# A change to a kernel

A Trainium2 kernel in raw Bass. Each change is traced through the code before it is run; then its result is given, and at the end why.

## The inputs

From the reference program:

~~~python
kernel_name = 'mk_prb_d1_jaxref_r8_5d4ddb'
_drawn_inputs = setup_inputs
def setup_inputs(seed: int=0):
    np.random.seed(seed)
    _w = jnp.asarray
    def _L0_attn_setup():
        import jax, jax.numpy as jnp
        import numpy as np
        B, S, D = (2, 256, 128)
        H, DH = (16, 64)
        SCALE = DH ** (-0.5)
        key = jax.random.key(seed)
        ks = jax.random.split(key, 5)
        def w(k, shape):
            return jax.random.normal(k, shape, dtype=jnp.float32) * 0.02
        return {'x': jax.random.normal(ks[0], (B, S, D), dtype=jnp.float32), 'Wq': w(ks[1], (D, H * DH)), 'Wk': w(ks[2], (D, H * DH)), 'Wv': w(ks[3], (D, H * DH)), 'Wo': w(ks[4], (H * DH, D)), 'bo': jnp.zeros((D,), dtype=jnp.float32)}
    _L0_attn_in = _L0_attn_setup()
    def _L0_ffn_setup():
        import jax, jax.numpy as jnp
        import numpy as np
        B, T, D, E = (4, 128, 128, 8)
        HD = 4 * D
        key = jax.random.key(seed)
        k1, k2, k3, k4 = jax.random.split(key, 4)
        std = 0.5 * D ** (-0.5)
        bound = 3.0 ** 0.5 * std
        x = jax.random.normal(k1, (B, T, D), dtype=jnp.float32)
        router_w = jax.random.normal(k2, (E, D), dtype=jnp.float32) * 0.02
        expert_fc = jax.random.uniform(k3, (E, D, HD), dtype=jnp.float32, minval=-bound, maxval=bound)
        expert_proj = jax.random.normal(k4, (E, D, HD), dtype=jnp.float32) * 0.02
        return {'x': x, 'router_w': router_w, 'expert_fc': expert_fc, 'expert_proj': expert_proj}
    _L0_ffn_in = _L0_ffn_setup()
    _d = {'L0_attn_x': _L0_attn_in['x'], 'L0_attn_Wq': _L0_attn_in['Wq'], 'L0_attn_Wk': _L0_attn_in['Wk'], 'L0_attn_Wv': _L0_attn_in['Wv'], 'L0_attn_Wo': _L0_attn_in['Wo'], 'L0_attn_bo': _L0_attn_in['bo'], 'L0_ffn_router_w': _L0_ffn_in['router_w'], 'L0_ffn_expert_fc': _L0_ffn_in['expert_fc'], 'L0_ffn_expert_proj': _L0_ffn_in['expert_proj']}
    _x0 = _d['L0_attn_x']
    _d['L0_attn_x'] = jax.random.normal(jax.random.fold_in(jax.random.key(seed), 1), (1, 2048, 128), dtype=_x0.dtype)
    del _x0
    return _d
def setup_inputs(seed=0):
    import zlib
    import numpy as np
    out = dict(_drawn_inputs(seed))
    spreads = {'L0_attn_bo': (0.0, 0.316)}
    factors = {'L0_attn_Wq': 8.0, 'L0_attn_Wk': 8.0, 'L0_attn_Wv': 8.0, 'L0_attn_Wo': 8.0}
    for name, (base, spread) in spreads.items():
        noise = np.random.default_rng([zlib.crc32(name.encode()), seed]).standard_normal(out[name].shape)
        drawn = base * np.exp(spread * noise) if base else spread * noise
        out[name] = jnp.asarray(drawn.astype(out[name].dtype))
    for name, factor in factors.items():
        out[name] = (out[name] * factor).astype(out[name].dtype)
    return out
~~~

## The kernel

This version passes the check below. Parts that the changes do not touch are left out, as marked.

~~~python
from contextlib import ExitStack
import numpy as np
import concourse.bass as bass
from concourse import mybir
F32 = mybir.dt.float32
F32R = mybir.dt.float32r
U32 = mybir.dt.uint32
I32 = mybir.dt.int32
ALU = mybir.AluOpType
ACT = mybir.ActivationFunctionType
AX = mybir.AxisListType
S, D, H, DH = 2048, 128, 16, 64
E, HD = 8, 512
P = 128
NT = S // P
QB = 512
JB = S // QB
TB = QB // P
PAIRS = H // 2
NB = PAIRS * JB
NC = HD // P
SCALE = DH ** -0.5
EPS = 1e-5
class Lin:
    def __init__(self, off, coef=0, i=None):
        self.off, self.coef, self.i = off, (coef if i is not None else 0), i
    def __add__(self, k):
        return Lin(self.off + k, self.coef, self.i)
    def __sub__(self, k):
        return self + (-k)
    def __floordiv__(self, k):
        assert self.coef % k == 0
        return Lin(self.off // k, self.coef // k, self.i)
    def __mod__(self, k):
        assert self.coef % k == 0
        return self.off % k
    def place(self, a, r=0):
        v = a * self.off + r
        return v if self.i is None else self.i * (a * self.coef) + v
    def times(self, a, r=0):
        assert self.i is None or a * self.off + r >= 1
        return self.place(a, r)
def wait(eng, sem, value):
    if isinstance(value, int) and value <= 0:
        return
    eng.wait_ge(sem, value)
# ... lines 47 to 49 left out
UNITS = 16
RING = 4
AT_DEN, AT_KV, AT_Q, AT_WO, AT_NM, AT_T = 2, (4, 10), 6, 8, 12, 13
# ... lines 53 to 59 left out
def layer(nc, x, wq, wk, wv, wo, bo, router_wT, fc, projT, out):
    with ExitStack() as ctx:
        def sb(name, shape, dt=F32):
            return ctx.enter_context(nc.sbuf_tensor(name, shape, dt))
        def sem(name):
            return ctx.enter_context(nc.semaphore(name))
        def bank(name, n=1):
            return ctx.enter_context(nc.psum_tensor(name, [P, n * QB], F32))
        Y = sb("Y", [P, NT, D])
        xT, xhi, xlo = sb("xT", [P, S]), sb("xhi", [P, S], F32R), sb("xlo", [P, S], F32R)
        ident, ones = sb("ident", [P, P]), sb("ones", [P, P])
        own = [slice(0, DH), slice(DH, P)]
        other = [slice(DH, P), slice(0, DH)]
        maxrow = [slice(DH, DH + 1), slice(0, 1)]
        K1, K2 = ([[sb(f"{n}_{k}{h}", [P, S], F32R) for h in range(2)] for k in range(2)] for n in ("K1", "K2"))
        Q1, Q2 = ([[sb(f"{n}_{k}{h}", [P, QB], F32R) for h in range(2)] for k in range(JB)] for n in ("Q1", "Q2"))
        V = [sb(f"V{k}", [P, NT, P]) for k in range(2)]
        qhi, qlo, khi, klo = (sb(n, [P, QB], F32R) for n in ("qhi", "qlo", "khi", "klo"))
        wraw = [sb(f"wraw{k}", [P, 3, P]) for k in range(2)]
        whi = [sb(f"whi{k}", [P, 2, P], F32R) for k in range(2)]
        wlo = [sb(f"wlo{k}", [P, 2, P], F32R) for k in range(2)]
        wo_s = [sb(f"wo{k}", [P, D]) for k in range(2)]
# ... lines 82 to 88 stand in the diff
        top, slot = sb("top", [P, NT]), sb("slot", [P, NT], U32)
        tiles_of, end, start_ = (sb(n_, [P, E]) for n_ in ("tiles_of", "end", "start"))
        past, owner, owner_i = sb("past", [P, TILES, E]), sb("owner", [P, TILES]), sb("owner_i", [P, TILES], I32)
        before_p, gate = sb("before_p", [P, P]), sb("gate", [P, E, NT])
        falling, tokens_in, tile_no, one_e = (
            sb(n_, [P, k]) for n_, k in (("falling", E), ("tokens_in", NT), ("tile_no", TILES), ("one_e", E)))
        tok, tokT, w1, w2 = sb("tok", [P, D]), sb("tokT", [P, P]), sb("w1", [P, HD]), sb("w2", [P, NC, D])
        up, hid, res = sb("up", [P, NC * P]), sb("hid", [P, NC * P]), sb("res", [P, D])
        sorted_x = nc.dram_tensor("sorted_x", (TILES * P, D), F32, kind="Internal").ap()
        sorted_y = nc.dram_tensor("sorted_y", (TILES * P, D), F32, kind="Internal").ap()
        osb, rd, on = sb("osb", [P, QB]), sb("rd", [P, QB]), sb("on", [P, QB])
        mx, nm = sb("mx", [P, 2, UNITS]), sb("nm", [P, 2, UNITS // 2])
        mrow = sb("mrow", [UNITS // 2, P], F32R)
        MB = [bank(f"MB{k}", 2) for k in range(2)]
        SB = [bank(f"SB{h}") for h in range(2)]
        OB, XB = bank("OB"), bank("XB")
        t_s, t_m, t_pv, t_q, t_k, t_v, t_den, t_wo, t_nm = (
            sem(f"t_{n}") for n in ("s", "m", "pv", "q", "k", "v", "den", "wo", "nm"))
        a_e, a_o, a_q, a_k, a_w, a_v, a_nm = (sem(f"a_{n}") for n in ("e", "o", "q", "k", "w", "v", "nm"))
        v_m, v_nm, v_q, v_k, v_w, v_a, v_rd, v_y = (
# ... lines 109 to 116 stand in the diff
            sem(n_) for n_ in ("d_tile", "t_tok", "t_up", "t_down", "a_tok", "a_up", "a_res", "g_hid", "d_res", "d_back", "v_back"))
        d_q, d_nm = ([sem(f"d_{n}{k}") for k in range(JB)] for n in ("q", "nm"))
        d_k, d_w, d_wo = ([sem(f"d_{n}{k}") for k in range(2)] for n in ("k", "w", "wo"))
        d_out = sem("d_out")
        QD, KD = 6 * 16, 6 * 16
        def unit(n, kt):
            g = UNITS + kt + LEAD
            return n + g // UNITS, g % UNITS
        def added(n, kt):
            return n.times(NT - 1, max(kt, 1))
        def kv_jobs(n):
            j = n % JB
            return [("k" if j < 2 else "v", n // JB + 1, 2 * (j % 2) + c) for c in range(2)]
        def schedule(eng, first, block, last):
            first()
            block(Lin(0))
            with eng.Fori(0, TURNS) as i:
                for b in range(1, LOOP + 1):
                    block(Lin(b, LOOP, i))
            for n in range(1 + LOOP * TURNS, NB):
                block(Lin(n))
            last()
        def before(n, limit):
            return n.i is not None or n.off < limit
        def q_ready(eng, m):
# ... lines 142 to 147 stand in the diff
            return a[:, j * TB:(j + 1) * TB, :]
        def over(a, n):
            return a.unsqueeze(2).to_broadcast([P, a.shape[1], n])
        def under(a, n):
            return a.unsqueeze(1).to_broadcast([P, n, a.shape[1]])
        def has_tile(n):
            return n.i is not None or 0 < n.off <= TILES
        with nc.Block() as block:
            @block.sync
            def _(sp):
                def load_w(pair):
                    k, cols = pair % 2, bass.ds(address(sp, pair.place(P)), P)
                    wait(sp, t_v, pair.times(JB, -JB))
                    for n, w in enumerate((wq, wk, wv)):
                        sp.dma_start(wraw[k][:, n, :], w[:, cols]).then_inc(d_w[k], 16)
                def load_wo(pair):
                    rows = bass.ds(address(sp, pair.place(P)), P)
                    if pair.i is not None or pair.off:
                        wait(sp, t_wo, pair.times(JB, 1 - JB))
                    sp.dma_start(wo_s[pair % 2][:, :], wo[rows, :]).then_inc(d_wo[pair % 2], 16)
                def copy(dst, src, s):
                    sp.dma_start(dst.bitcast(F32), src.bitcast(F32)).then_inc(s, 16)
                def spread_q(m):
                    k = m % JB
                    wait(sp, v_q, m.times(1, 1))
                    for h in range(2):
                        copy(Q1[k][h][own[h], :], qhi[own[h], :], d_q[k])
                        copy(Q2[k][h][own[h], :], qhi[own[h], :], d_q[k])
                        copy(Q1[k][h][other[h], :], qlo[own[h], :], d_q[k])
                def spread_k(pair, c):
                    k, q = pair % 2, slice(c * QB, (c + 1) * QB)
                    wait(sp, v_k, pair.times(JB, c + 1))
                    for h in range(2):
# ... lines 181 to 186 stand in the diff
                    wait(sp, g_c, 1)
                    for h in range(2):
                        copy(Q2[k][h][maxrow[h], :], mrow[h * TB:(h + 1) * TB, :], d_nm[k])
                def load_tile(r):
                    e = sp.value_load(owner_i[0:1, bass.ds(r.place(1), 1)], min_val=0, max_val=E - 1)
                    sp.dma_start(tok[:, :], sorted_x[bass.ds(r.place(P), P), :]).then_inc(d_tile, 16)
                    sp.dma_start(w1[:, :], fc[bass.ds(e, 1), :, :].rearrange("e d h -> d (e h)")).then_inc(d_tile, 16)
                    sp.dma_start(w2[:, :, :], projT[bass.ds(e, 1), :, :].rearrange("e (c p) d -> p (e c) d", p=P))\
                      .then_inc(d_tile, 16)
                def store_tile(r):
                    wait(sp, a_res, r.times(1, 1))
                    sp.dma_start(sorted_y[bass.ds(r.place(P), P), :], res[:, :]).then_inc(d_res, 16)
                def first():
                    xv = x.rearrange("o (t p) d -> p (o t) d", p=P)
                    for j in range(JB):
                        sp.dma_start(chunk(Y, j), chunk(xv, j)).then_inc(d_x[j], 16)
# ... lines 203 to 215 stand in the diff
                    pair = n // JB
                    if has_tile(n):
# ... lines 218 to 234 stand in the diff
                        place_max(n + 1)
                def last():
                    ov = out.rearrange("o (t p) d -> p (o t) d", p=P)
                    for j in range(JB):
                        sp.wait_ge(v_y, NB - JB + j + 1)
                        sp.dma_start(ov[:, j * TB:(j + 1) * TB, :], Y[:, j * TB:(j + 1) * TB, :]).then_inc(d_out, 16)
                    sp.wait_ge(d_out, 16 * JB)
                schedule(sp, first, one, last)
            @block.gpsimd
            def _(pool):
                def add(n, kt):
# ... lines 246 to 252 left out
                    pool.tensor_tensor(a[:, :], src[:, :], EX[1][kt % RING][:, :], ALU.add).then_inc(g_a, 1)
                def normalise(n):
                    wait(pool, v_rd, n.times(1, 1))
                    wait(pool, a_o, n.times(1, 1))
                    pool.tensor_tensor(on[:, :], osb[:, :], rd[:, :], ALU.mult).then_inc(g_on, 1)
                def square(r):
                    wait(pool, a_up, r.times(1, 1))
                    pool.tensor_tensor(hid[:, :], up[:, :], up[:, :], ALU.mult).then_inc(g_hid, 1)
                def indexed(k):
                    return bass.IndirectOffsetOnAxis(ap=slot[:, k:k + 1], axis=0)
                def sort_tokens(ks):
                    pool.wait_ge(v_slot, 1)
                    pool.wait_ge(d_res, 16)
                    for k in ks:
                        pool.indirect_dma_start(sorted_x, indexed(k), xn[:, k, :], None).then_inc(d_sort, 16)
                def fetch_results(ks):
                    pool.wait_ge(d_res, 16 * (TILES + 1))
                    pool.wait_ge(t_pv, NT * (NB - JB))
                    for k in ks:
                        pool.indirect_dma_start(V[0][:, k, :], None, sorted_y, indexed(k)).then_inc(d_back, 16)
                def first():
                    pool.memset(res[:, :], 0.0).then_inc(g_i, 1)
                    pool.memset(eps[:, :], EPS).then_inc(g_i, 1)
                    pool.memset(ident[:, :], 0.0).then_inc(g_i, 1)
                    pool.wait_ge(g_i, 3)
                    pool.affine_select(out=ident[:, :], in_=ident[:, :], compare_op=ALU.not_equal, fill=1.0,
                                       base=0, pattern=[[-1, P]], channel_multiplier=1).then_inc(g_i, 1)
                    pool.memset(ones[:, :], 1.0).then_inc(g_i, 1)
                    pool.wait_ge(g_i, 5)
# ... lines 282 to 286 left out
                    for a, n, step, base in ((falling, E, -1, E), (tokens_in, NT, P, 0), (tile_no, TILES, 1, 0)):
                        ins = pool.iota(a[:, :], [[step, n]], base=base, channel_multiplier=0,
                                        allow_small_or_imprecise_dtypes=True)
                    ins.then_inc(g_i, 1)
                    pool.wait_ge(g_i, 6)
                    ins = []
                    for h in range(2):
                        for k in range(2):
                            pool.memset(K2[k][h][other[h], :].bitcast(F32), 0.0)
                        for k in range(JB):
                            ins.append(pool.memset(Q2[k][h][other[h], :].bitcast(F32), 0.0))
                    ins[-1].then_inc(g_c, 1)
                    pool.wait_ge(g_c, 1)
                    for h in range(2):
                        for k in range(2):
                            ins = pool.memset(K2[k][h][maxrow[h], :].bitcast(F32), 1.0)
                    ins.then_inc(g_c, 1)
# ... lines 304 to 310 stand in the diff
                        add(n, kt)
                        if kt == 5 and not (n.i is None and n.off == 0):
                            normalise(n - 1)
                        if kt == AT_UP + 1 and has_tile(n):
                            square(n - 1)
                        if kt >= 8 and n.i is None and n.off == 0:
                            sort_tokens((2 * kt - NT, 2 * kt - NT + 1))
                        if n.i is None and n.off == NB - JB:
                            fetch_results((kt,) if kt > 1 else (0, 1))
                schedule(pool, first, one, lambda: normalise(Lin(NB - 1)))
            @block.scalar
            def _(act):
                def exps(n, kt):
                    for h in range(2):
# ... lines 325 to 329 left out
                        act.activation(EX[h][kt % RING][:, :], SB[h][:, :], ACT.Exp).then_inc(a_e, 1)
                def split_w(pair):
                    k = pair % 2
                    wait(act, d_w[k], (pair // 2).times(48, 48))
                    wait(act, t_q, pair.times(JB, -JB))
                    act.activation(whi[k][:, :, :], wraw[k][:, 0:2, :], ACT.Copy).then_inc(a_w, 1)
                def high_q(m, XB=XB):
                    wait(act, t_q, m.times(1, 1))
                    if before(m, 1) and m.i is None:
                        pass
                    else:
                        q_ready(act, m - 1)
                    act.activation(qhi[:, :], XB[:, :], ACT.Copy, scale=SCALE).then_inc(a_q, 1)
                def kv(kind, pair, c, XB=XB):
                    if kind == "k":
                        wait(act, t_k, pair.times(JB, c + 1))
                        if c:
                            wait(act, d_k[pair % 2], (pair // 2).times(JB * KD, c * KD))
                        elif not (pair.i is None and pair.off == 0):
                            k_ready(act, pair - 1)
                        act.activation(khi[:, :], XB[:, :], ACT.Copy).then_inc(a_k, 1)
                    else:
                        wait(act, t_v, pair.times(JB, c + 1))
                        wait(act, t_pv, pair.times(NT * JB, 1 - NT * JB))
                        act.activation(V[pair % 2][:, c * TB:(c + 1) * TB, :].rearrange("p t d -> p (t d)"), XB[:, :],
                                       ACT.Copy).then_inc(a_v, 1)
                def max_rows(m):
                    wait(act, t_nm, m.times(1, 1))
                    if not (m.i is None and m.off == 0):
                        old = m - 1
                        wait(act, d_nm[old % JB], (old // JB).times(32, 32))
                    act.activation(mrow[:, :], XB[0:UNITS // 2, 0:P], ACT.Copy).then_inc(a_nm, 1)
                def take_o(n):
# ... lines 363 to 381 stand in the diff
                def rectify(r):
                    wait(act, t_up, r.times(1, 1))
                    act.activation(up[:, :], XB[:, :], ACT.Relu).then_inc(a_up, 1)
                def take_result(r):
                    wait(act, t_down, r.times(1, 1))
# ... lines 387 to 401 stand in the diff
                            if kind == "v":
                                kv("v", Lin(0), c)
                            else:
                                high_q(Lin(c))
                    max_rows(Lin(0))
                def one(n):
                    for kt in range(NT):
# ... lines 409 to 416 left out
                        if kt == 0 and not (n.i is None and n.off == 0):
                            take_o(n - 1)
                        if kt == 1 and n % JB == 0 and before(n, NB - JB):
                            split_w(n // JB + 1)
                        if kt in AT_KV and before(n, NB - JB):
                            kv(*kv_jobs(n)[AT_KV.index(kt)])
                        if kt == AT_Q and before(n, NB - 3):
                            high_q(n + 3)
                        if kt == AT_T and before(n, NB - 1):
                            max_rows(n + 1)
# ... lines 427 to 435 stand in the diff
                    dve.tensor_reduce(nm[:, m % 2, :], mx[:, m % 2, :].rearrange("p (a b) -> p a b", b=2), AX.X,
                                      ALU.max, negate=True).then_inc(v_nm, 1)
                def add(n, kt):
                    a = acc[0][n % 2]
                    wait(dve, a_e, n.times(2 * NT, 2 * kt + 1))
                    if kt == 1:
                        src = EX[0][0]
                    else:
                        wait(dve, v_a, n.times(NT - 1, kt - 1))
                        src = a
                    dve.tensor_tensor(a[:, :], src[:, :], EX[0][kt % RING][:, :], ALU.add).then_inc(v_a, 1)
                def low_w(pair):
# ... lines 448 to 472 stand in the diff
                    ins.then_inc(v_r, 1)
                    dve.wait_ge(v_r, routed[0])
                def choose():
                    logit = XB[:, 0:NT * E].rearrange("p (t e) -> p e t", e=E)
                    by_tile = logit.rearrange("p e t -> p t e")
                    dve.wait_ge(t_lg, 1)
                    dve.wait_ge(g_i, 6)
                    step(dve.tensor_reduce(top[:, :], by_tile, AX.X, ALU.max))
                    step(dve.tensor_tensor(pick[:, :, :], logit, under(top[:, :], E), ALU.is_equal))
                    step(dve.tensor_tensor(pick[:, :, :], pick[:, :, :], over(falling[:, :], NT), ALU.mult))
                    step(dve.tensor_reduce(top[:, :], pick[:, :, :].rearrange("p e t -> p t e"), AX.X, ALU.max))
# ... lines 484 to 507 left out
                def take_back(j):
                    dve.wait_ge(d_back, 16 * NT)
                    dve.wait_ge(v_y, NB - JB)
                    dve.tensor_tensor(chunk(Y, j), chunk(Y, j), chunk(V[0], j), ALU.add).then_inc(v_back, 1)
                def low_q(m, XB=XB):
                    wait(dve, a_q, m.times(1, 1))
                    dve.scalar_tensor_tensor(out=qlo[:, :], in0=XB[:, :], scalar=SCALE, in1=qhi[:, :],
                                             op0=ALU.mult, op1=ALU.subtract).then_inc(v_q, 1)
                def low_k(pair, c, XB=XB):
                    wait(dve, a_k, pair.times(JB, c + 1))
                    dve.tensor_tensor(klo[:, :], XB[:, :], khi[:, :], ALU.subtract).then_inc(v_k, 1)
                def invert(n):
                    wait(dve, t_den, n.times(1, 1))
                    dve.reciprocal(rd[:, :], XB[:, :]).then_inc(v_rd, 1)
                def sum_up(n):
                    wait(dve, t_wo, n.times(1, 1))
                    if n.i is None and n.off == NB - JB:
                        dve.wait_ge(v_back, JB)
# ... lines 526 to 545 stand in the diff
                    for u in range(LEAD - 1):
                        maxima(Lin(1), u)
                def one(n):
                    start = n.i is None and n.off == 0
                    for kt in range(NT):
                        m, u = unit(n, kt - 1)
                        if before(m, NB):
                            maxima(m, u)
                        if kt > 1:
                            add(n, kt - 1)
                        if kt == 0 and not start:
                            add(n - 1, NT - 1)
# ... lines 558 to 561 left out
                        if kt in AT_KV and before(n, NB - JB):
                            kind, pair, c = kv_jobs(n)[AT_KV.index(kt)]
# ... lines 564 to 573 left out
                        if kt == AT_WO:
                            if start:
                                dve.wait_ge(g_y, JB)
                            else:
                                sum_up(n - 1)
                        if kt == AT_NM and before(n, NB - 1):
                            minus_max(n + 1)
                def last():
                    add(Lin(NB - 1), NT - 1)
                    invert(Lin(NB - 1))
                    sum_up(Lin(NB - 1))
                schedule(dve, first, one, last)
            @block.tensor
            def _(pe):
                freed = [None]
                def take_spare(sem_, value):
                    if freed[0]:
# ... lines 591 to 601 stand in the diff
                    pe.wait_ge(d_c, 32)
                    for k in range(NT):
                        mm = pe.matmul(XB[:, k * E:(k + 1) * E], xT[:, k * P:(k + 1) * P], rw[:, :], start=True, stop=True)
                    mm.then_inc(t_lg, 1)
                def ranks():
                    take_spare(v_mask, 2)
                    pe.wait_ge(g_i, 6)
# ... lines 609 to 612 left out
                def turn_tokens(r):
                    take_spare(a_tok, r.times(1, 1))
                    wait(pe, d_tile, r.times(48, 48))
                    pe.transpose(XB[:, 0:P], tok[:, :], ident[:, :]).then_inc(t_tok, 1)
                def expert_up(r):
                    take_spare(a_up, r.times(1, 1))
                    wait(pe, a_tok, r.times(1, 1))
                    for c in range(NC):
                        mm = pe.matmul(XB[:, c * P:(c + 1) * P], w1[:, c * P:(c + 1) * P], tokT[:, :], start=True, stop=True)
                    mm.then_inc(t_up, 1)
                def expert_down(r):
                    take_spare(a_res, r.times(1, 1))
                    wait(pe, g_hid, r.times(1, 1))
                    for c in range(NC):
                        mm = pe.matmul(XB[:, 0:D], hid[:, c * P:(c + 1) * P], w2[:, c, :], start=(c == 0), stop=(c == NC - 1))
                    mm.then_inc(t_down, 1)
                def scores(n, kt):
                    par, k, keys = (n // JB) % 2, n % JB, slice(kt * P, (kt + 1) * P)
                    for h in range(2):
                        wait(pe, a_e, n.times(2 * NT, 2 * kt + h - 1))
                        if kt == 0:
                            q_ready(pe, n)
                        pe.matmul(SB[h][:, :], K1[par][h][:, keys], Q1[k][h][:, :], start=True, stop=False)
                        if kt == 0 and h == 0:
# ... lines 637 to 652 stand in the diff
                    wait(pe, a_e, n.times(2 * NT, 2 * kt + 2))
                    if kt == 0:
                        wait(pe, a_o, n.times(1))
                        wait(pe, a_v, (n // JB).times(JB, JB))
                    for h in range(2):
                        mm = pe.matmul(OB[own[h], :], V[(n // JB) % 2][:, kt, own[h]], EX[h][kt % RING][:, :],
                                       start=(kt == 0), stop=(kt == NT - 1))
                    mm.then_inc(t_pv, 1)
                def split_product(w, par, c, XB):
                    q = slice(c * QB, (c + 1) * QB)
                    pe.matmul(XB[:, :], whi[par][:, w, :], xhi[:, q], start=True, stop=False)
                    pe.matmul(XB[:, :], wlo[par][:, w, :], xhi[:, q], start=False, stop=False)
                    return pe.matmul(XB[:, :], whi[par][:, w, :], xlo[:, q], start=False, stop=True)
                def make_q(m, bank=XB):
                    if bank is XB:
                        take_spare(v_q, m.times(1, 1))
                    wait(pe, v_w, (m // JB).times(1, 1))
                    split_product(0, (m // JB) % 2, m % JB, bank).then_inc(t_q, 1)
                def make_kv(kind, pair, c, bank=XB):
                    if kind == "k":
# ... lines 673 to 675 left out
                        split_product(1, pair % 2, c, bank).then_inc(t_k, 1)
                    else:
                        take_spare(a_v, pair.times(JB, c + 1))
                        wait(pe, d_w[pair % 2], (pair // 2).times(48, 48))
                        for k in range(TB):
                            tok = slice((c * TB + k) * P, (c * TB + k + 1) * P)
                            mm = pe.matmul(XB[:, k * P:(k + 1) * P], xT[:, tok], wraw[pair % 2][:, 2, :],
                                           start=True, stop=True)
                        mm.then_inc(t_v, 1)
                def denominators(n):
# ... lines 686 to 688 left out
                    for h in range(2):
                        mm = pe.matmul(XB[own[h], :], ones[:, 0:DH], acc[h][n % 2][:, :], start=True, stop=True)
                    mm.then_inc(t_den, 1)
                def project(n):
# ... lines 693 to 696 left out
                    for q in range(TB):
                        mm = pe.matmul(XB[:, q * P:(q + 1) * P], on[:, q * P:(q + 1) * P], wo_s[pair % 2][:, :],
                                       start=True, stop=True)
                    mm.then_inc(t_wo, 1)
                def turn_max(m):
                    take_spare(a_nm, m.times(1, 1))
                    wait(pe, v_nm, m.times(1, 1))
                    pe.transpose(XB[0:UNITS // 2, 0:P], nm[:, m % 2, :], ident[:, :]).then_inc(t_nm, 1)
                def first():
                    pe.wait_ge(g_i, 4)
                    for j in range(JB + 1):
                        if j < JB:
                            turn_x(j)
# ... lines 710 to 719 stand in the diff
                                make_kv("v", Lin(0), c)
                            else:
                                make_q(Lin(c))
                    turn_max(Lin(0))
                    for u in range(LEAD):
                        max_unit(Lin(1), u)
                def one(n):
                    start = n.i is None and n.off == 0
                    if n.i is not None and n.off == 1:
# ... lines 729 to 770 left out
def kernel(L0_attn_x, L0_attn_Wq, L0_attn_Wk, L0_attn_Wv, L0_attn_Wo, L0_attn_bo, L0_ffn_router_w, L0_ffn_expert_fc,
# ... lines 772 to 775 left out
    ins = {
# ... lines 777 to 780 left out
    ins = {n: np.ascontiguousarray(a) for n, a in ins.items()}
# ... lines 782 to 786 left out
~~~

## The check

Each version is built for the chip and then run in the instruction-level simulator with its race detector on. The run must end, and the outputs must be finite and agree with the reference within bounds. A version can fail by a data race, a semaphore race, a deadlock, NaN or inf, wrong values, a read of memory that it has not written, or a refusal by the build. The simulator fills memory that was never written with NaN and refuses most reads of bytes that still belong to an earlier tile. The race detector takes semaphore waits and drains, with what follows from them, as order. Queue order serves between TensorE's matmuls and transposes, except in the row-tile case below; on another engine it does not order a compute instruction's write after an earlier compute instruction's read, whatever the distance. It also counts as data races, when nothing orders them, two engines on one PSUM bank and 32-partition quadrant, reads included; two matmuls from different row tiles of one tiling mode into one bank and quadrant; and two Pool instructions in which different Q7 cores both read or both write the same 16 partitions, the cores being counted from each operand's start partition. A wait on an engine's compute instruction covers its earlier compute instructions. Most reads of SBUF or PSUM bytes last written under another tensor's name are refused, padding included.

## Change 1, to the kernel above

~~~diff
--- before.py
+++ after.py
@@ -82,7 +82,8 @@
         EX = [[sb(f"ex{h}{k}", [P, QB]) for k in range(RING)] for h in range(2)]
         acc = [[sb(f"acc{h}{k}", [P, QB]) for k in range(2)] for h in range(2)]
         xn = V[1]
-        mean, var, std, rstd = (sb(n_, [P, NT]) for n_ in ("mean", "var", "std", "rstd"))
+        total_x, minus_mean, var, std, rstd, shift = (
+            sb(n_, [P, NT]) for n_ in ("total_x", "minus_mean", "var", "std", "rstd", "shift"))
         bob, eps = sb("bob", [P, D]), sb("eps", [P, 1])
         rw = sb("rw", [P, E])
         pick, mask, total, cum, place = (sb(n_, [P, E, NT]) for n_ in ("pick", "mask", "total", "cum", "place"))
@@ -109,8 +110,9 @@
             sem(f"v_{n}") for n in ("m", "nm", "q", "k", "w", "a", "rd", "y"))
         g_a, g_on, g_c = sem("g_a"), sem("g_on"), sem("g_c")
         d_x, d_c = [sem(f"d_x{j}") for j in range(JB)], sem("d_c")
-        v_ln, v_xc, v_xn, a_sq, a_std, t_x, a_x, a_hi, v_lo, g_y, g_i = (
-            sem(n_) for n_ in ("v_ln", "v_xc", "v_xn", "a_sq", "a_std", "t_x", "a_x", "a_hi", "v_lo", "g_y", "g_i"))
+        v_ln, v_mean, v_rs, v_sh, a_xn, a_sq, a_std, t_x, a_x, v_lo, g_y, g_i = (sem(n_) for n_ in (
+            "v_ln", "v_mean", "v_rs", "v_sh", "a_xn", "a_sq", "a_std", "t_x", "a_x", "v_lo", "g_y", "g_i"))
+        a_q0 = sem("a_q0")
         d_zero, t_lg, t_rk, v_r, v_mask, v_slot, v_own, d_sort = (
             sem(n_) for n_ in ("d_zero", "t_lg", "t_rk", "v_r", "v_mask", "v_slot", "v_own", "d_sort"))
         d_tile, t_tok, t_up, t_down, a_tok, a_up, a_res, g_hid, d_res, d_back, v_back = (
@@ -142,6 +144,8 @@
             wait(eng, d_q[m % JB], (m // JB).times(QD, QD))
         BETWEEN = {1: ("v", 0), 3: ("v", 1), 5: ("v", 2), 7: ("v", 3), 9: ("q", 1), 12: ("q", 2)}
         START = [SB[0], SB[1], OB, XB]
+        TX = [MB[j % 2][:, j // 2 * QB:(j // 2 + 1) * QB] for j in range(JB)]
+        ORDER = list(range(0, UNITS, 2)) + list(range(1, UNITS, 2))
         def k_ready(eng, pair):
             wait(eng, d_k[pair % 2], (pair // 2).times(JB * KD, JB * KD))
         def chunk(a, j):
@@ -181,6 +185,19 @@
                         copy(K1[k][h][own[h], q], khi[own[h], :], d_k[k])
                         copy(K1[k][h][other[h], q], khi[own[h], :], d_k[k])
                         copy(K2[k][h][own[h], q], klo[own[h], :], d_k[k])
+                def spread_k0(c):
+                    q = slice(c * QB, (c + 1) * QB)
+                    sp.wait_ge(a_k, c + 1)
+                    for h in range(2):
+                        copy(K1[0][h][other[h], q], K1[0][h][own[h], q], d_k[0])
+                    sp.wait_ge(v_k, c + 1)
+                    sp.sem_inc(d_k[0], KD - 32)
+                def spread_q0():
+                    sp.wait_ge(v_q, 1)
+                    for h in range(2):
+                        copy(Q1[0][h][other[h], :], qlo[own[h], :], d_q[0])
+                    sp.wait_ge(a_q0, 1)
+                    sp.sem_inc(d_q[0], QD - 32)
                 def place_max(m):
                     k = m % JB
                     wait(sp, a_nm, m.times(1, 1))
@@ -203,13 +220,15 @@
                     load_w(Lin(0))
                     sp.dma_start(rw[:, :], router_wT).then_inc(d_c, 16)
                     sp.dma_start(bob[:, :], bo.rearrange("(o d) -> o d", o=1).to_broadcast([P, D])).then_inc(d_c, 16)
+                    for c in range(JB):
+                        spread_k0(c)
+                        if c == 0:
+                            spread_q0()
                     load_w(Lin(1))
                     load_wo(Lin(0))
                     sp.wait_ge(g_i, 1)
                     sp.dma_start(sorted_x.rearrange("(r p) d -> p r d", p=P), under(res[:, :], TILES)).then_inc(d_res, 16)
-                    for c in range(JB):
-                        spread_k(Lin(0), c)
-                    for m in range(3):
+                    for m in (1, 2):
                         spread_q(Lin(m))
                     place_max(Lin(0))
                 def one(n):
@@ -218,17 +237,18 @@
                         sp.wait_ge(d_sort, 16 * NT)
                         sp.wait_ge(v_own, 1)
                         load_tile(n - 1)
-                    if before(n, NB - JB):
-                        for kind, p, c in kv_jobs(n):
-                            if kind == "k":
-                                spread_k(p, c)
                     if n % JB == 1:
                         if before(n, NB - 2 * JB):
                             load_w(pair + 2)
+                        if before(n, NB - JB):
+                            load_wo(pair + 1)
+                    spread = kv_jobs(n) if before(n, NB - JB) and n % JB < 2 else [None, None]
+                    if spread[0]:
+                        spread_k(*spread[0][1:])
                     if before(n, NB - 3):
                         spread_q(n + 3)
-                    if n % JB == 1 and before(n, NB - JB):
-                        load_wo(pair + 1)
+                    if spread[1]:
+                        spread_k(*spread[1][1:])
                     if has_tile(n):
                         store_tile(n - 1)
                     if before(n, NB - 1):
@@ -304,7 +324,7 @@
                     pool.wait_ge(g_c, 2)
                     pool.wait_ge(d_c, 32)
                     for j in range(JB):
-                        pool.wait_ge(v_xc, j + 1)
+                        pool.wait_ge(a_xn, j + 1)
                         pool.tensor_tensor(chunk(Y, j), chunk(Y, j), under(bob[:, :], TB), ALU.add).then_inc(g_y, 1)
                 def one(n):
                     for kt in range(1, NT):
@@ -363,19 +383,39 @@
                     wait(act, t_pv, n.times(NT, NT))
                     act.activation(osb[:, :], OB[:, :], ACT.Copy).then_inc(a_o, 1)
                 def root(j):
-                    act.wait_ge(v_xc, j + 1)
-                    act.wait_ge(g_i, 2)
+                    act.wait_ge(v_mean, j + 1)
                     for k in range(j * TB, (j + 1) * TB):
-                        ins = act.activation(EX[1][j][:, k % TB * D:(k % TB + 1) * D], xn[:, k, :], ACT.Square, accum_out=var[:, k:k + 1])
+                        ins = act.activation(EX[1][j][:, k % TB * D:(k % TB + 1) * D], Y[:, k, :], ACT.Square,
+                                             bias=minus_mean[:, k:k + 1], accum_out=var[:, k:k + 1])
                     ins.then_inc(a_sq, 1)
                     act.wait_ge(a_sq, j + 1)
                     c = slice(j * TB, (j + 1) * TB)
                     act.activation(std[:, c], var[:, c], ACT.Sqrt, bias=eps[:, 0:1], scale=1.0 / D).then_inc(a_std, 1)
+                def rows(j):
+                    act.wait_ge(v_sh, j + 1)
+                    for k in range(j * TB, (j + 1) * TB):
+                        ins = act.activation(xn[:, k, :], Y[:, k, :], ACT.Identity, bias=shift[:, k:k + 1],
+                                             scale=rstd[:, k:k + 1])
+                    ins.then_inc(a_xn, 1)
                 def turned(j):
                     q = slice(j * QB, (j + 1) * QB)
                     act.wait_ge(t_x, j + 1)
-                    act.activation(xhi[:, q], MB[j % 2][:, 0:QB], ACT.Copy).then_inc(a_hi, 1)
-                    act.activation(xT[:, q], MB[j % 2][:, 0:QB], ACT.Copy).then_inc(a_x, 1)
+                    act.activation(xhi[:, q], TX[j], ACT.Copy)
+                    act.activation(xT[:, q], TX[j], ACT.Copy).then_inc(a_x, 1)
+                def high_k0(c):
+                    act.wait_ge(t_k, c + 1)
+                    for h in range(2):
+                        ins = act.activation(K1[0][h][own[h], c * QB:(c + 1) * QB], START[c][own[h], :], ACT.Copy)
+                    ins.then_inc(a_k, 1)
+                def high_q0():
+                    act.wait_ge(t_q, 1)
+                    for h in range(2):
+                        ins = act.activation(Q1[0][h][own[h], :], SB[0][own[h], :], ACT.Copy, scale=SCALE)
+                    ins.then_inc(a_q, 1)
+                    act.wait_ge(a_q, 1)
+                    for h in range(2):
+                        ins = act.activation(Q2[0][h][own[h], :], Q1[0][h][own[h], :], ACT.Copy)
+                    ins.then_inc(a_q0, 1)
                 def copy_tokens(r):
                     wait(act, t_tok, r.times(1, 1))
                     act.activation(tokT[:, :], XB[:, 0:P], ACT.Copy).then_inc(a_tok, 1)
@@ -387,15 +427,21 @@
                     wait(act, d_res, r.times(16, 16))
                     act.activation(res[:, :], XB[:, 0:D], ACT.Copy).then_inc(a_res, 1)
                 def first():
-                    split_w(Lin(0))
-                    for j in range(JB + 2):
-                        if j < JB:
-                            root(j)
-                        if 1 <= j <= JB:
-                            turned(j - 1)
-                        if j >= 2:
-                            kv("k", Lin(0), j - 2, START[j - 2])
-                    high_q(Lin(0), SB[0])
+                    act.wait_ge(g_i, 2)
+                    act.activation(std[:, 0:1], eps[:, 0:1], ACT.Sqrt)
+                    for s_ in range(JB + 3):
+                        if s_ < JB:
+                            root(s_)
+                        if s_ == 1:
+                            split_w(Lin(0))
+                        if 1 <= s_ < JB + 1:
+                            rows(s_ - 1)
+                        if 2 <= s_ < JB + 2:
+                            turned(s_ - 2)
+                        if s_ >= 3:
+                            high_k0(s_ - 3)
+                            if s_ == 3:
+                                high_q0()
                     for u in range(UNITS):
                         if u in BETWEEN:
                             kind, c = BETWEEN[u]
@@ -427,9 +473,10 @@
                 schedule(act, first, one, lambda: take_o(Lin(NB - 1)))
             @block.vector
             def _(dve):
-                def maxima(m, u):
-                    wait(dve, t_m, m.times(UNITS, u + 1))
-                    dve.tensor_reduce(mx[:, m % 2, u:u + 1], MB[u % 2][:, :], AX.X, ALU.max).then_inc(v_m, 1)
+                def maxima(m, i, u=None):
+                    u = i if u is None else u
+                    wait(dve, t_m, m.times(UNITS, i + 1))
+                    dve.tensor_reduce(mx[:, m % 2, u:u + 1], MB[i % 2][:, :], AX.X, ALU.max).then_inc(v_m, 1)
                 def minus_max(m):
                     wait(dve, v_m, m.times(UNITS, UNITS))
                     wait(dve, t_nm, m.times(1, -1))
@@ -448,25 +495,34 @@
                     k = pair % 2
                     wait(dve, a_w, pair.times(1, 1))
                     dve.tensor_tensor(wlo[k][:, :, :], wraw[k][:, 0:2, :], whi[k][:, :, :], ALU.subtract).then_inc(v_w, 1)
-                def centre(j):
+                def means(j):
                     c = slice(j * TB, (j + 1) * TB)
                     dve.wait_ge(d_x[j], 16)
-                    dve.tensor_reduce(mean[:, c], chunk(Y, j), AX.X, ALU.add).then_inc(v_ln, 1)
-                    dve.wait_ge(v_ln, 2 * j + 1)
-                    dve.tensor_scalar(mean[:, c], mean[:, c], 1.0 / D, None, ALU.mult).then_inc(v_ln, 1)
-                    dve.wait_ge(v_ln, 2 * j + 2)
-                    dve.tensor_tensor(chunk(xn, j), chunk(Y, j), over(mean[:, c], D), ALU.subtract).then_inc(v_xc, 1)
-                def scale(j):
+                    dve.tensor_reduce(total_x[:, c], chunk(Y, j), AX.X, ALU.add).then_inc(v_ln, 1)
+                    dve.wait_ge(v_ln, j + 1)
+                    dve.tensor_scalar(minus_mean[:, c], total_x[:, c], -1.0 / D, None, ALU.mult).then_inc(v_mean, 1)
+                def scales(j):
                     c = slice(j * TB, (j + 1) * TB)
                     dve.wait_ge(a_std, j + 1)
-                    dve.reciprocal(rstd[:, c], std[:, c]).then_inc(v_xn, 1)
-                    dve.wait_ge(v_xn, 2 * j + 1)
-                    dve.tensor_tensor(chunk(xn, j), chunk(xn, j), over(rstd[:, c], D), ALU.mult).then_inc(v_xn, 1)
+                    dve.reciprocal(rstd[:, c], std[:, c]).then_inc(v_rs, 1)
+                    dve.wait_ge(v_rs, j + 1)
+                    dve.tensor_tensor(shift[:, c], minus_mean[:, c], rstd[:, c], ALU.mult).then_inc(v_sh, 1)
                 def low_x(j):
                     q = slice(j * QB, (j + 1) * QB)
-                    dve.wait_ge(a_hi, j + 1)
                     dve.wait_ge(a_x, j + 1)
                     dve.tensor_tensor(xlo[:, q], xT[:, q], xhi[:, q], ALU.subtract).then_inc(v_lo, 1)
+                def low_k0(c):
+                    q = slice(c * QB, (c + 1) * QB)
+                    dve.wait_ge(a_k, c + 1)
+                    for h in range(2):
+                        ins = dve.tensor_tensor(K2[0][h][own[h], q], START[c][own[h], :], K1[0][h][own[h], q], ALU.subtract)
+                    ins.then_inc(v_k, 1)
+                def low_q0():
+                    dve.wait_ge(a_q, 1)
+                    for h in range(2):
+                        ins = dve.scalar_tensor_tensor(out=qlo[own[h], :], in0=SB[0][own[h], :], scalar=SCALE,
+                                                       in1=Q1[0][h][own[h], :], op0=ALU.mult, op1=ALU.subtract)
+                    ins.then_inc(v_q, 1)
                 routed = [0]
                 def step(ins):
                     routed[0] += 1
@@ -526,20 +582,23 @@
                     y = Y[:, (n % JB) * TB:(n % JB + 1) * TB, :].rearrange("p t d -> p (t d)")
                     dve.tensor_tensor(y, XB[:, :], y, ALU.add).then_inc(v_y, 1)
                 def first():
-                    for j in range(JB + 3):
-                        if j < JB:
-                            centre(j)
-                        if 1 <= j <= JB:
-                            scale(j - 1)
-                        if j == 1:
+                    means(0)
+                    means(1)
+                    for s_ in range(1, JB + 3):
+                        if s_ < JB + 1:
+                            scales(s_ - 1)
+                        if s_ < JB - 1:
+                            means(s_ + 1)
+                        if s_ == 1:
                             low_w(Lin(0))
-                        if 2 <= j <= JB + 1:
-                            low_x(j - 2)
-                        if j >= 3:
-                            low_k(Lin(0), j - 3, START[j - 3])
-                    low_q(Lin(0), SB[0])
+                        if 2 <= s_ < JB + 2:
+                            low_x(s_ - 2)
+                        if s_ >= 3:
+                            low_k0(s_ - 3)
+                        if s_ == 3:
+                            low_q0()
                     for u in range(UNITS):
-                        maxima(Lin(0), u)
+                        maxima(Lin(0), u, ORDER[u])
                         if u in BETWEEN and BETWEEN[u][0] == "q":
                             low_q(Lin(BETWEEN[u][1]))
                     minus_max(Lin(0))
@@ -591,11 +650,9 @@
                         wait(pe, *freed[0])
                     freed[0] = (sem_, value)
                 def turn_x(j):
-                    pe.wait_ge(v_xn, 2 * j + 2)
-                    if j >= 2:
-                        pe.wait_ge(a_x, j - 1)
+                    pe.wait_ge(a_xn, j + 1)
                     for k in range(TB):
-                        mm = pe.transpose(MB[j % 2][:, k * P:(k + 1) * P], xn[:, j * TB + k, :], ident[:, :])
+                        mm = pe.transpose(TX[j][:, k * P:(k + 1) * P], xn[:, j * TB + k, :], ident[:, :])
                     mm.then_inc(t_x, 1)
                 def logits():
                     take_spare(v_mask, 1)
@@ -637,16 +694,18 @@
                             wait(pe, d_nm[k], (n // JB).times(32, 32))
                             wait(pe, g_c, 2)
                         pe.matmul(SB[h][:, :], K2[par][h][:, keys], Q2[k][h][:, :], start=False, stop=True).then_inc(t_s, 1)
-                def max_unit(m, u):
+                def max_unit(m, i, u=None):
+                    u = i if u is None else u
                     h, q, half = u // 8, u % 8 // 2, u % 2
                     par, k = (m // JB) % 2, m % JB
-                    wait(pe, v_m, m.times(UNITS, u - 1))
-                    if u == 0:
+                    wait(pe, v_m, m.times(UNITS, i - 1))
+                    if i == 0:
                         q_ready(pe, m)
-                        k_ready(pe, m // JB)
+                        if m.i is not None or m.off:
+                            k_ready(pe, m // JB)
                     for c in range(2):
                         keys = slice((2 * half + c) * QB, (2 * half + c + 1) * QB)
-                        mm = pe.matmul(MB[u % 2][:, c * QB:(c + 1) * QB], Q1[k][h][:, q * P:(q + 1) * P],
+                        mm = pe.matmul(MB[i % 2][:, c * QB:(c + 1) * QB], Q1[k][h][:, q * P:(q + 1) * P],
                                        K1[par][h][:, keys], start=True, stop=True)
                     mm.then_inc(t_m, 1)
                 def times_v(n, kt):
@@ -710,10 +769,16 @@
                         if j:
                             pe.wait_ge(v_lo, j)
                             make_kv("k", Lin(0), j - 1, START[j - 1])
-                    pe.wait_ge(v_k, 1)
-                    make_q(Lin(0), SB[0])
+                        if j == 2:
+                            pe.wait_ge(v_k, 1)
+                            make_q(Lin(0), SB[0])
+                    pe.wait_ge(a_x, JB)
                     for u in range(UNITS):
-                        max_unit(Lin(0), u)
+                        if u == 0:
+                            pe.wait_ge(d_k[0], 2 * KD)
+                        elif u == UNITS // 2:
+                            pe.wait_ge(d_k[0], JB * KD)
+                        max_unit(Lin(0), u, ORDER[u])
                         if u in BETWEEN:
                             kind, c = BETWEEN[u]
                             if kind == "v":
~~~

### Trace

1. The hunks in order.
   - Stats: `mean` becomes `total_x`, `minus_mean`, `shift`, each [P,16].
   - Semaphores: `v_mean`, `v_rs`, `v_sh`, `a_xn`, `a_q0` replace `v_xc`, `v_xn`, `a_hi`.
   - `TX` spreads the transposes over four MB banks; `ORDER` is 0,2,..,14,1,3,..,15.
   - SP: `spread_k0` and `spread_q0` (two copies plus `sem_inc` each); `load_wo` and `spread_k` move in `one`.
   - Pool: waits `a_xn`.
   - ACT: `root`, `rows`, `turned`, `high_k0`, `high_q0`, and a warm-up Sqrt into `std`.
   - DVE: `means`, `scales`, `low_x`, `low_k0`, `low_q0`, and `maxima` with i and u split.
   - PE: `turn_x`, `max_unit`, early `make_q`, and waits on `d_k[0]` at `2 * KD` and `JB * KD`.

2. Statistics. `means(j)` increments `v_ln` to j+1, waits for it, then writes `minus_mean`. `root(j)` waits `v_mean` j+1, squares Y - mean, waits `a_sq` j+1, then takes the root. `scales(j)` waits `a_std` j+1; that chain includes `v_mean`, so its `minus_mean` read is ordered. Its `rstd` read follows the `v_rs` wait. `rows(j)` computes rstd*Y + shift, with shift = -mean*rstd, which is the old value. Does the warm-up write to `std[:, 0:1]` race with `root(0)`'s write to `std`? The latter follows `act.wait_ge(a_sq, 1)`, an increment by a later ACT instruction, which covers the warm-up. `eps` is ready by `g_i` 2. Closed.

3. Y and xn. Pool's in-place Y add now waits `a_xn` j+1. That covers ACT's earlier reads and, through `v_sh`, DVE's reduction. `turn_x` waits the same count. `sort_tokens` follows Pool's earlier `a_xn` waits. Closed.

4. PSUM in the opening. `TX[0..3]` are MB0 low, MB1 low, MB0 high and MB1 high, four separate banks, so dropping the `a_x` reuse wait is sound. The first `max_unit` follows `pe.wait_ge(a_x, JB)`. The K products use SB0, SB1, OB and XB. `make_q(Lin(0), SB[0])` follows `v_k` 1, and `low_k0(0)` comes after ACT's read through `a_k` 1. ACT finishes both reads in `turned` before `a_x`; DVE touches only SBUF there. `high_k0` and `low_k0` on one bank are separated by `a_k`, and `high_q0` and `low_q0` by `a_q`. Closed.

5. Can the opening deadlock? PE at j=2 waits `v_k` 1. DVE reaches `low_k0(0)` at s_=3 after `scales(2)` and `low_x(1)`. ACT at s_=3 runs `root(3)`, whose `means(3)` was issued by DVE at s_=2. It then runs `rows(2)`, needing `scales(2)`; `turned(1)`, needing `turn_x(1)` from PE; and `high_k0(0)`, needing `t_k` 1 from PE at j=1. None depends on `make_q`. Before it, PE's `turn_x(2)` needs `rows(2)` and `make_kv` needs `v_lo` 2, both reached. `high_q0` then gets `t_q` 1. The last trip ends with `high_k0(3)` at s_=6. No cycle.

6. Q for block 0. ACT writes own rows of Q1 and Q2, DVE writes qlo, and the copies fill Q1's other rows: 2*16 + 64 = 96 = QD. Is the DVE qlo write safe from later reuse? `low_q(1)` waits `a_q` 2, and `high_q(1)` waits `q_ready(0)` at 96, the full total. No later `d_q[0]` increment is due before spread_q(4). Q2's own rows follow `a_q0` into the `sem_inc`. All 96 must arrive, so the count names both copies. Operand start partitions agree (0/0 and 64/64). Closed.

7. Block reorder on SP. At n=4p+1, `load_wo(p+1)` waits `t_wo` 4p+1, given by `project` of block 4p at AT_WO = 8. The spreads now stand behind it. ACT's c=2 at kt 4 needs `d_k` for two chunks, from the previous block. The c=3 job at kt 10 needs c=2's spread, issued after kt 8. `high_q(n+3)` at kt 6 needs the previous block's q spread. No cycle in the printed lines.

8. K for pair 0. Per chunk, `spread_k0(c)` waits `a_k` c+1, issues two copies of 16 into K1[0][h][other], waits `v_k` c+1, then adds KD - 32 = 64. Per chunk that is 96, and over four chunks 384 = JB*KD. The second PE wait, 384, is the full total, so it names every copy.

9. The first PE wait is `pe.wait_ge(d_k[0], 2 * KD)`, 192, before `max_unit(Lin(0), 0, 0)`. The even units read K1[0][h] columns of chunks 0 and 1, all 128 rows, including the copied ones. Are chunks 2 and 3 kept from incrementing until that wait has passed? PE issues all four K products before it. ACT's `high_k0(2)` waits only `t_k` 3, and DVE's `low_k0(2)` waits `a_k` 3. SP's `spread_k0(2)` waits only `a_k` 3 and `v_k` 3. Between chunks SP waits for no `d_k`; `spread_q0` waits `v_q` and `a_q0`. Nothing depends on PE passing 192.

10. Numbers for that wait. The SP increments of chunks 0, 1 and 2 alone make 3*64 = 192, with no copy landed. Or chunks 0, 1 and 2 give 192 plus any part of their 96 copy counts. So 192 does not mean the four copies of chunks 0 and 1 have landed. Does queue order help? The Trainium skill's DMA page says completion is not FIFO per issuing engine, and that two DMAs in flight sharing one semaphore can fill each other's count. The older path held chunk c back with `wait(act, d_k[pair % 2], ... c * KD)`; `high_k0` has no such line. The suspicion stands: different increments can meet the wait, and chunk 2's are unordered with it.

11. A consequence: the matmul reading K1[0][h][other[h]] would be unordered with its DMA writer. That data race has the ambiguous count as its root.

12. Remaining places. `maxima` and `max_unit` use i for banks and counts and u for the column, consistently; Lin(1) units use u = i. `k_ready` is skipped only for block 0, where the 384 wait precedes the odd units. K2 own rows come from DVE and are covered by `v_k` before `sem_inc`; K2 other rows are covered by `g_c`. Nothing further found.

13. Weighing. Statistics, banks, Q and liveness close. The one fault is the partial count 192 on `d_k[0]` while chunks 2 and 3 increment freely. On a benign schedule the values would be right, so the forecast is the detector's complaint about the semaphore at PE's first wait, ahead of the data race it implies.

Verdict before the run: it fails with a semaphore race (chance of passing: 17 in 100).

### Result

The version failed with a semaphore race.

~~~text
SemaphoreRace: PE (I-7907) waits for semaphore $172 d_k0 >= 192, which can be met by SP (I-62) (incremented it to 16), SP (I-63) (incremented it to 32), SP (I-65) (incremented it to 96), SP (I-72) (incremented it to 112), SP (I-73) (incremented it to 128), SP (I-75) (incremented it to 192) and also by SP (I-63) (incremented it to 32), SP (I-65) (incremented it to 96), SP (I-72) (incremented it to 112), SP (I-73) (incremented it to 128), SP (I-75) (incremented it to 192), SP (I-77) (incremented it to 208): on hardware the wait may pass after either.
~~~

## Trying a fix

Step 10 found this. On `d_k[0]`, I-62, I-63 and I-65 are chunk 0's copies and `sem_inc`, I-72, I-73 and I-75 chunk 1's, and I-77, reaching 208, is likely chunk 2's first copy, standing in for I-62. Chunk 2 must wait until all 192 have arrived.

~~~diff
--- before.py
+++ after.py
@@ -222,4 +222,6 @@
                     sp.dma_start(bob[:, :], bo.rearrange("(o d) -> o d", o=1).to_broadcast([P, D])).then_inc(d_c, 16)
                     for c in range(JB):
+                        if c == 2:
+                            sp.wait_ge(d_k[0], 2 * KD)
                         spread_k0(c)
                         if c == 0:
~~~

Before chunk 2, the increments issued on `d_k[0]` total exactly 192, so SP's wait names them all. Those of chunks 2 and 3 then follow the counted ones, and PE's waits at 192 and 384 are both unambiguous. SP waits only for copies and increments it has already issued, so no cycle arises. The remaining risk is a second fault hidden by the first, in the reordered spreads or in left-out lines. Chance of passing: 84 in 100.

The patched version passed the check.

The run confirms that the wait before chunk 2 clears the message and brings no deadlock; the patched version was not run on a chip. The patch cures the fault and gives up only the overlap of the copies of chunks 0 and 1 with SP's later work. "Chunk 2 must wait" is too strong: with a separate semaphore for each half, no such wait is needed. The printed lines show no other place to mend.

## Why change 1 failed

The rule comes from the Trainium skill's DMA page: DMAs in flight on one semaphore can fill each other's count. Before the change, PE used `k_ready`, the full total, and ACT's wait on `c * KD` held back the next K chunk. A chip could be harmed too: the matmul could read K1 rows not yet landed.

The trace in hindsight. The forecast was right. Steps 9 and 10 decided it, and both hold. The result settles the doubt about the partial count. Step 11's data race is the same fault's consequence; the patched version does not have it, since the count of 192 now stands for all the increments of chunks 0 and 1. Step 7 kept to the printed lines, while PE's block loop is left out; the patched version keeps that reordering, and its pass shows no deadlock there in the simulator.

To carry over. When a wait on a DMA semaphore asks for part of its total, check that each increment it does not count is ordered after the wait, or after the increments that it does count. Look especially where a rewrite drops an intermediate wait that had held back the next chunk.
